# A change to a kernel

A Trainium2 kernel in raw Bass. Each change is traced through the code before it is run; then its result is given, and at the end why.

## The inputs

From the reference program:

~~~python
kernel_name = 'mk_adj_preln_d4_adj_r2_356be4'
~~~

The reference program's inputs, by name, type and shape:

~~~text
x: float32 [2048, 512]
adj: float32 [2048, 2048]
L0_gnn_W_seq: float32 [512, 512]
L0_gnn_a1: float32 [32]
L0_gnn_a2: float32 [32]
L0_gnn_W_out: float32 [512, 512]
L0_gnn_b_out: float32 [512]
L1_gnn_W: float32 [8, 512, 64]
L1_gnn_a1: float32 [8, 64]
L1_gnn_a2: float32 [8, 64]
L1_gnn_W1: float32 [256, 512]
L1_gnn_b1: float32 [256]
L1_gnn_W2: float32 [128, 256]
L1_gnn_b2: float32 [128]
L1_gnn_W3: float32 [256, 128]
L1_gnn_b3: float32 [256]
L1_gnn_W4: float32 [512, 256]
L1_gnn_b4: float32 [512]
L2_gnn_adj_scaling_factor: float32 []
L2_gnn_weight: float32 [512, 512]
L2_gnn_wgt_alpha: float32 []
L2_gnn_act_alpha: float32 []
L2_gnn_act_alpha2: float32 []
~~~

## The kernel

This version passes the check below. Parts that the changes do not touch are left out, as marked.

~~~python
from contextlib import ExitStack, contextmanager
import numpy as np
import concourse.bass as bass
from concourse import mybir
ALU = mybir.AluOpType
ACT = mybir.ActivationFunctionType
AXX = mybir.AxisListType.X
dt = mybir.dt
F32, F16, BF16, U8, I8, I32, FP8 = dt.float32, dt.float16, dt.bfloat16, dt.uint8, dt.int8, dt.int32, dt.float8e4
ds = bass.ds
P = 128
N, D = 2048, 512
NT = N // P
KT = D // P
CH = 4
NC = NT // CH
CW = CH * P
BANK = 512
MAGIC = 1.5 * 2.0 ** 23
EDGE = 64.0
VSCALE = 16.0
LO = 2048.0
EPS = 1e-5
# ... lines 24 to 30 left out
class Ring:
    def __init__(self, sem, depth):
        self.sem, self.depth = sem, depth
    def fill(self, eng):
        eng.sem_inc(self.sem, self.depth)
    def free(self, eng, t):
        eng.wait_ge(self.sem, t + 1)
    def over(self, eng, t):
        eng.wait_ge(self.sem, t + 1 + self.depth)
class Chain:
    def __init__(self, eng, sem, start=0):
        self.eng, self.sem, self.count = eng, sem, start
    def __call__(self, ins):
        ins.then_inc(self.sem, 1)
        self.count = self.count + 1
        self.eng.wait_ge(self.sem, self.count)
# ... lines 47 to 51 left out
def scope(nc, ctx):
    def sb(name, shape, dtype):
        return ctx.enter_context(nc.sbuf_tensor(name, shape, dtype))
    def pb(name, shape, dtype=F32):
        return ctx.enter_context(nc.psum_tensor(name, shape, dtype))
    def sem(name):
        SEMS.append(nc.alloc_semaphore(name))
# ... lines 59 to 196 stand in the diff
        act.wait_ge(s_var, 1)
        act.activation(k.sd[:], k.rv[:], ACT.Sqrt).then_inc(s_sd, 1)
        return
    dve.tensor_scalar(k.rv[:], k.mv[:, :, 1], EPS, None, ALU.add).then_inc(s_var, 1)
# ... lines 201 to 204 left out
def newton(dve, did, r, v, tmp):
    did(dve.tensor_tensor(tmp, r, r, ALU.mult))
    did(dve.tensor_tensor(tmp, tmp, v, ALU.mult))
    did(dve.tensor_scalar(tmp, tmp, -0.5, 1.5, ALU.mult, ALU.add))
    did(dve.tensor_tensor(r, r, tmp, ALU.mult))
LN_STEPS = 6
def project(nc, k, i):
    H = k.heads[i]
    with ExitStack() as ctx:
        sb, pb, sem = scope(nc, ctx)
        w = sb(f"pw{i}", [P, KT, D], F32)
        h = [sb(f"ph{i}_{s}", [P, D], F32) for s in range(2)]
        hT = [sb(f"phT{i}_{s}", [P, KT, CW], F32) for s in range(2)]
        hs = sb(f"phs{i}", [P, NC, KT], F32)
        hb = sb(f"phb{i}", [P, KT, P], F32)
        psT = [pb(f"ppsT{i}_{s}", [P, KT, P]) for s in range(2)]
        psV = [pb(f"ppsV{i}_{s}", [P, D]) for s in range(2)]
        psR = [pb(f"ppsR{i}_{s}", [P, CW]) for s in range(2)]
        w_in, s_var, s_sd, s_ln = (sem(f"p{n}{i}") for n in ("w_in", "var", "sd", "ln"))
        h_ready, v_ready, r_ready, m_ready = (sem(f"p{n}{i}") for n in ("h_ready", "v_ready", "r_ready", "m_ready"))
# ... lines 225 to 270 stand in the diff
            ln_finish(k, act, None, s_var, s_sd)
            act.wait_ge(s_ln, LN_STEPS)
            def norm_to(t, b):
# ... lines 274 to 276 left out
                act.activation(h[b][:], k.X[:, ds(t, 1), :].rearrange("p t n -> p (t n)"), ACT.Relu,
                               bias=k.nmr[:, ds(t, 1)], scale=k.rstd[:, ds(t, 1)]).then_inc(h_ready, 1)
            def values(t, b):
                act.wait_ge(v_ready, t + 1)
                act.activation(k.V[:, ds(t, 1), :].rearrange("p t n -> p (t n)"), psV[b][:], ACT.Copy).then_inc(v_taken.sem, 1)
            def degrees(t, s):
                act.wait_ge(s8_diag, t + 1)
                if not (isinstance(t, int) and t == 0):
                    act.wait_ge(deg_moved, t)
                passed(act, act_passed)
                act.activation(junk[:], S8[s][:].bitcast(FP8), ACT.Copy, accum_out=dsum[:]).then_inc(s8_deg, 1)
                act.wait_ge(s8_deg, t + 1)
                passed(act, act_passed)
                act.activation(k.deg[:, ds(t, 1)], dsum[:], ACT.Copy).then_inc(deg_moved, 1)
            def chunk(c):
                for s in range(CH):
# ... lines 293 to 328 stand in the diff
                for s in range(CH):
                    t = 4 * c + s
                    dve.wait_ge(t_done, t + 1)
# ... lines 332 to 380 stand in the diff
            def turn(c, s):
                t = 4 * c + s
                pe.wait_ge(h_ready, t + 1)
                hT_taken.free(pe, t)
                for f in range(KT):
                    last = pe.transpose(psT[s % 2][:, f, :], h[s % 2][:, f * P:(f + 1) * P], k.ident[:])
                last.then_inc(t_done, 1)
            def values(c, s, b):
                t = 4 * c + s
                hT_taken.over(pe, t)
                v_taken.free(pe, t)
                for f in range(KT):
                    last = pe.matmul(psV[s % 2][:], hT[b][:, f, s * P:(s + 1) * P], w[:, f, :], start=(f == 0), stop=(f == KT - 1))
                last.then_inc(v_ready, 1)
            for c in range(NC):
                b = c % 2
                turn(c, 0)
                for s in range(CH):
                    if s + 1 < CH:
# ... lines 400 to 417 stand in the diff
        sb, pb, sem = scope(nc, ctx)
        f4 = sb(f"f4_{i}", [P, N], F32)
        f2 = sb(f"f2_{i}", [64, N], F32)
        t0 = sb(f"ft_{i}", [H, N], F32)
        t1 = sb(f"fu_{i}", [H, N], F32)
        t2 = sb(f"fv_{i}", [H, N], F32)
# ... lines 424 to 429 stand in the diff
        def _(sp):
            sp.dma_start(k.a_dram[0:H, :], k.arow[0:H, :]).then_inc(s_o, 16)
            sp.wait_ge(s_o, 16)
        @block.gpsimd
        def _(pool):
            pool.memset(f4[:], 0.0).then_inc(s_z, 1)
            pool.memset(f2[:], 0.0).then_inc(s_z, 1)
        @block.vector
        def _(dve):
# ... lines 439 to 442 left out
            did(dve.tensor_scalar(t0[:], k.arow[0:H, :], mx[:, 0:1], 1.0 - SLOPE, ALU.add, ALU.mult))
            did(dve.tensor_scalar(t1[:], t0[:], 0.0, None, ALU.min))
            did(dve.tensor_scalar(t2[:], t0[:], -1.0, 0.0, ALU.mult, ALU.min))
# ... lines 446 to 451 stand in the diff
                dve.wait_ge(s_t, 2)
                dve.tensor_copy(k.rc[:, q, :, 0:H], ps4[:, :, 32 * q:32 * q + H])
                dve.tensor_scalar(k.cc[:, q, :, 0:H], ps4[:, :, 64 + 32 * q:64 + 32 * q + H], VSCALE, None, ALU.mult)
        @block.scalar
        def _(act):
            act.wait_ge(s_z, 1)
            act.wait_ge(s_d, 3)
            act.activation(f4[64:64 + H, :], k.brow[0:H, :], ACT.Exp, bias=mx[:, 1:2]).then_inc(s_e, 1)
            act.activation(f4[96:96 + H, :], k.brow[0:H, :], ACT.Exp, bias=mx[:, 2:3], scale=SLOPE).then_inc(s_e, 1)
            act.wait_ge(s_d, 6)
            act.activation(f4[0:H, :], t1[:], ACT.Exp).then_inc(s_e, 1)
            act.activation(f4[32:32 + H, :], t2[:], ACT.Exp).then_inc(s_e, 1)
        @block.tensor
        def _(pe):
            pe.wait_ge(s_b, 2)
# ... lines 467 to 472 stand in the diff
            last.then_inc(s_t, 1)
def attend(nc, k, i):
    H = k.heads[i]
# ... lines 476 to 484 left out
    with ExitStack() as ctx:
        sb, pb, sem = scope(nc, ctx)
# ... lines 487 to 490 left out
        S = 3 if len(cg) < G else 2
# ... lines 492 to 506 left out
        block = ctx.enter_context(nc.Block())
        def started(n, lag=0):
            return not isinstance(n, int) or n >= lag
        def running(n, lag=0):
# ... lines 511 to 711 left out
        sb, pb, sem = scope(nc, ctx)
        w = sb("wout", [P, KT, D], F32)
        bias = sb("bout", [P, D], F32)
# ... lines 715 to 718 left out
        psT = [pb(f"o_psT{s}", [P, KT, P]) for s in range(2)]
        psO = [pb(f"o_psO{s}", [P, D]) for s in range(2)]
        w_in, x_in, x_out = sem("o_w_in"), sem("o_x_in"), sem("o_x_out")
# ... lines 722 to 725 left out
        block = ctx.enter_context(nc.Block())
# ... lines 727 to 738 left out
            def tile(c, s, first):
                t = 4 * c + s
                if not (first and s < 2):
                    pool.wait_ge(t_done, t - 1)
                pool.tensor_copy(o[s % 2][:], k.V[:, ds(t, 1), :].rearrange("p t n -> p (t n)")).then_inc(o_copied, 1)
# ... lines 744 to 751 left out
            def turn(c, s):
                t = 4 * c + s
                pe.wait_ge(o_copied, t + 1)
                oT_taken.free(pe, t)
                for f in range(KT):
                    last = pe.transpose(psT[s % 2][:, f, :], o[s % 2][:, f * P:(f + 1) * P], k.ident[:])
                last.then_inc(t_done, 1)
# ... lines 759 to 768 left out
            def chunk(c):
                turn(c, 0)
                for s in range(CH):
                    if s + 1 < CH:
                        turn(c, s + 1)
                    product(c, s)
# ... lines 775 to 821 left out
def aggregate(dve, k, st_made):
    dve.wait_ge(st_made, NT)
    for t in range(NT):
        dve.bn_aggr(k.mv[:, t, :], k.bn6[:, t, :])
def finish1(nc, k):
    with ExitStack() as ctx:
        sb, pb, sem = scope(nc, ctx)
        w1 = sb("w1", [P, 4, 256], F32)
        w2 = sb("w2", [P, 2, P], F32)
# ... lines 831 to 834 left out
        st = [sb(f"m_st{s}", [P, D], F32) for s in range(2)]
# ... lines 836 to 842 left out
        psT = [pb(f"m_psT{s}", [P, KT, P]) for s in range(2)]
        psM = [pb(f"m_psM{s}", [P, CW]) for s in range(2)]
        psO = [pb(f"m_psO{s}", [P, D]) for s in range(CH)]
        w_in, x_in, st_made, x_made = sem("m_w_in"), sem("m_x_in"), sem("m_stats"), sem("m_x")
        steps, e_made, en_made, t_done = sem("m_steps"), sem("m_exp"), sem("m_enc"), sem("m_turned")
        layer, relu, p_done, z_made = sem("m_layer"), sem("m_relu"), sem("m_product"), sem("m_z")
        eT_made, at8_in = sem("m_eT_made"), sem("m_at8_in")
        block = ctx.enter_context(nc.Block())
# ... lines 851 to 970 left out
def support(nc, k):
    AHEAD = 2
    with ExitStack() as ctx:
        sb, pb, sem = scope(nc, ctx)
# ... lines 975 to 978 left out
        psT = [pb(f"q_psT{s}", [P, KT, 2 * P], BF16) for s in range(2)]
# ... lines 980 to 984 left out
        block = ctx.enter_context(nc.Block())
# ... lines 986 to 990 left out
        def exists(t):
            return not isinstance(t, int) or t < NT
        def before(t, lag):
            return not isinstance(t, int) or t >= lag
# ... lines 995 to 1012 left out
            def quantise(t, s):
                a = y[s % 2][:]
                did = Chain(dve, y_steps, 2 * t)
                dve.wait_ge(y_made, t + 1)
                did(dve.tensor_scalar(a, a, sc[:, 11:12], 1.0, ALU.mult, ALU.min))
                did(dve.tensor_scalar(a, a, 15.0, MAGIC, ALU.mult, ALU.add))
                dve.tensor_scalar(k.Q[:, ds(t, 1), :].rearrange("p t n -> p (t n)"), a, -MAGIC, None, ALU.add).then_inc(q_made, 1)
# ... lines 1020 to 1034 left out
            def chunk(c):
                for s in range(CH):
                    t = CH * c + s
                    pool.wait_ge(h_capped, t + 1)
                    passed(pool, pool_passed)
                    pool.tensor_scalar(h[s][:], h[s][:], 15.0, MAGIC, ALU.mult, ALU.add).then_inc(h_rounded, 1)
# ... lines 1041 to 1045 left out
            def norm(t, s):
                if before(t, CH):
                    act.wait_ge(x_ready, t - (CH - 1))
                    passed(act, act_passed)
                act.activation(h[s][:], k.X[:, ds(t, 1), :].rearrange("p t n -> p (t n)"), ACT.Relu,
                               bias=k.nmr[:, ds(t, 1)], scale=k.rstd[:, ds(t, 1)]).then_inc(h_ready, 1)
# ... lines 1052 to 1075 left out
        def _(pe):
# ... lines 1077 to 1083 left out
            def chunk(c):
# ... lines 1085 to 1098 left out
def propagate(nc, k):
    with ExitStack() as ctx:
        sb, pb, sem = scope(nc, ctx)
        S8 = sb("S8", [P, NT, N], U8)
# ... lines 1103 to 1106 left out
        dinv, dt_, dm, fac = (sb(f"l_{n}", [P, NT], F32) for n in ("dinv", "dtmp", "dzs", "dys"))
        zero_if = sb("l_guard", [P, NT], F32)
        ps = pb("l_ps", [P, 8, BANK])
        a_in = [sem(f"l_a_in{q}") for q in range(4)]
        names = ("deg_steps", "col", "prod", "stats", "ln", "sd", "z", "zhi", "zlo", "taken")
# ... lines 1112 to 1118 stand in the diff
                sp.dma_start(S8[:, 4 * q:4 * q + 4, :], k.s8_dram[q * CW:(q + 1) * CW, :].rearrange("(t p) n -> p t n", p=P)).then_inc(a_in[q], 16)
            with sp.Fori(0, NT) as t:
                sp.wait_ge(taken, 2 * NT + t + 1)
                sp.dma_start(k.out[ds(P * t, P), :], k.X[:, ds(t, 1), :].rearrange("p t n -> p (t n)")).then_inc(s_out, 16)
            sp.wait_ge(s_out, 16 * NT)
# ... lines 1124 to 1126 left out
        def _(pool):
            def columns(r, t, s, src, first):
                if not (first and s < 2):
                    pool.wait_ge(p_done, NT * r + t - 1)
                pool.tensor_copy(col[s % 2][:].bitcast(I32), src[:].bitcast(I32)[:, :, ds(t * 32, 32)]).then_inc(c_made, 1)
# ... lines 1132 to 1188 left out
        def _(dve):
# ... lines 1190 to 1192 left out
            dve.wait_ge(root, 1)
# ... lines 1194 to 1202 left out
            def residual(t):
                dve.wait_ge(p_done, t + 1)
                dve.scalar_tensor_tensor(k.X[:, t, :], ps[:, t % 8, :], k.scal[:, 7:8], k.X[:, t, :], ALU.mult, ALU.add).then_inc(taken, 1)
# ... lines 1206 to 1225 stand in the diff
                    dve.wait_ge(z_hi, t + 1)
                    dve.tensor_tensor(Z[:, t, 1, :], zf[t % CH][:], Z[:, t, 0, :], ALU.subtract).then_inc(z_lo, 1)
            for c in range(NC):
# ... lines 1229 to 1234 left out
            with every(dve, 0, NT, 2) as t:
                for s in range(2):
                    dve.wait_ge(p_done, NT + t + (s + 1))
                    dve.tensor_scalar(zf[s][:], ps[:, 4 * s, :], fac[:, ds(t + s, 1)], None, ALU.mult).then_inc(taken, 1)
                    dve.wait_ge(z_hi, NT + t + (s + 1))
                    dve.tensor_tensor(Y[:, ds(t + s, 1), 1, :].rearrange("p t n -> p (t n)"), zf[s][:],
                                      Y[:, ds(t + s, 1), 0, :].rearrange("p t n -> p (t n)"), ALU.subtract).then_inc(z_lo, 1)
# ... lines 1242 to 1250 left out
def program(nc, args, out):
    SEMS.clear()
    k = Kept()
    k.x, k.adj, k.w = args["x"], args["adj"], [args["W0"], args["W1"]]
# ... lines 1255 to 1258 left out
    k.s_adj, k.s_wgt, k.s_act, k.s_act2, k.w2 = args["s_adj"], args["s_wgt"], args["s_act"], args["s_act2"], args["w2"]
    k.out = out
    k.heads = (16, 8)
# ... lines 1262 to 1266 left out
    k.a8_dram = nc.dram_tensor("a8_dram", [N, N], U8, kind="Internal").ap()
    k.at8_dram = nc.dram_tensor("at8_dram", [P, NT, N], U8, kind="Internal").ap()
    k.s8_dram = nc.dram_tensor("s8_dram", [N, N], U8, kind="Internal").ap()
    k.x1_dram = nc.dram_tensor("x1_dram", [N, D], F32, kind="Internal").ap()
    k.a_dram = nc.dram_tensor("a_dram", [HM, N], F32, kind="Internal").ap()
    with ExitStack() as ctx:
        sb, pb, sem = scope(nc, ctx)
# ... lines 1274 to 1280 stand in the diff
        k.wq = sb("wq", [P, KT, D], BF16)
        k.wab = sb("wab", [P, 2, KT, 64], F32)
        k.scal = sb("scal", [P, 12], F32)
        k.bn6 = sb("bn6", [P, NT, 6], F32)
        k.mv = sb("mv", [P, NT, 2], F32)
        k.rv, k.sd, k.rstd, k.nmr = (sb(n, [P, NT], F32) for n in ("rv", "sd", "rstd", "nmr"))
        k.meanV = sb("meanV", [P, D], F32)
# ... lines 1288 to 1290 left out
        k.V = sb("V", [P, NT, D], F32)
        for i in range(2):
            with ExitStack() as rows:
                sr = scope(nc, rows)[0]
                k.X = sr(f"X_{i}", [P, NT, D], F32)
                k.arow, k.brow = sr(f"arow{i}", [HM, N], F32), sr(f"brow{i}", [HM, N], F32)
                if i == 0:
# ... lines 1298 to 1304 stand in the diff
        k.X = sb("X_2", [P, NT, D], F32)
        finish1(nc, k)
# ... lines 1307 to 1334 left out
~~~

## The check

Each version is built for the chip and then run in the instruction-level simulator with its race detector on. The run must end, and the outputs must be finite and agree with the reference within bounds. A version can fail by a data race, a semaphore race, a deadlock, NaN or inf, wrong values, a read of memory that it has not written, or a refusal by the build. The simulator fills memory that was never written with NaN and refuses most reads of bytes that still belong to an earlier tile.

## Change 1, to the kernel above

~~~diff
--- before.py
+++ after.py
@@ -59,138 +59,223 @@
         return SEMS[-1]
     return sb, pb, sem
 def prepare(nc, k):
+    H = k.heads[0]
     with ExitStack() as ctx:
         sb, pb, sem = scope(nc, ctx)
-        stage = [sb(f"stage{s}", [P, N], F32) for s in range(4)]
+        stage = [sb(f"stage{s}", [P, N], F32) for s in range(CH)]
+        ab = [sb(f"ab{s}", [P, N], BF16) for s in range(2)]
         a8 = [sb(f"a8_{s}", [P, N], U8) for s in range(2)]
-        wl = [sb(f"wl{i}", [P, KT, D], F32) for i in range(2)]
-        av = sb("av", [P, 4, D], F32)
-        prod = [sb(f"prod{b}", [P, KT, D], F32) for b in range(2)]
-        onesb = sb("onesb", [P, P], BF16)
-        adj_ps = pb("adj_ps", [P, 8, BANK])
-        adj_in = [sem(f"adj_in{s}") for s in range(4)]
+        w = sb("w0", [P, KT, D], F32)
+        av = sb("av0", [P, 2, D], F32)
+        prod = [k.V[:, NT - KT * (j + 1):NT - KT * j, :] for j in range(2)]
+        h = [sb(f"h0_{s}", [P, D], F32) for s in range(2)]
+        hT = [sb(f"hT0_{s}", [P, KT, P], F32) for s in range(2)]
+        ps_a = pb("adj_ps", [P, 2, NT, P], BF16)
+        psT = pb("h_ps", [P, KT, P])
+        psV = [pb(f"v_ps{s}", [P, D]) for s in range(2)]
+        psR = pb("r_ps", [P, P])
+        adj_in = [sem(f"adj_in{s}") for s in range(CH)]
         a8_out = [sem(f"a8_out{s}") for s in range(2)]
-        ready, setup = sem("consts_ready"), sem("consts_setup")
-        wl_in, sc_in, x_in, x_stat = sem("wl_in"), sem("sc_in"), sem("x_in"), sem("x_stat")
-        turned, made, cnt, emp = sem("adj_turned"), sem("a8_made"), sem("edges_counted"), sem("empty_made")
-        multiplied, folded = sem("w_multiplied"), sem("w_folded")
-        cleared = sem("wab_cleared")
-        taken = Ring(sem("adj_taken"), 2)
+        x_in = [sem(f"x_in{c}") for c in range(NC)]
+        consts, setup, cleared, wl_in, sc_in = (sem(f"s_{n}") for n in ("consts", "setup", "cleared", "wl_in", "sc_in"))
+        ab_made, a_turned, a_taken, a8_made = (sem(f"s_{n}") for n in ("ab_made", "adj_turned", "adj_taken", "a8_made"))
+        multiplied, folded = sem("s_multiplied"), sem("s_folded")
+        stats, stats_in, ln, sd_made = (sem(f"s_{n}") for n in ("stats", "stats_in", "ln", "sd"))
+        h_made, h_turned, hT_made, v_done, v_taken, r_done, r_taken = (
+            sem(f"s_{n}") for n in ("h", "h_turned", "hT", "v_done", "v_taken", "r_done", "r_taken"))
+        k.at8_out = sem("at8_out")
         block = ctx.enter_context(nc.Block())
         @block.sync
         def _(sp):
-            def tiles(c):
-                for s in range(CH):
-                    sp.wait_ge(turned, 4 * c + (s - 3))
-                    sp.wait_ge(made, 4 * c + (s - 3))
-                    sp.dma_start(stage[s][:], k.adj[ds(512 * c + 128 * s, P), :]).then_inc(adj_in[s], 16)
-            for s in range(4):
+            def tokens(c):
+                sp.dma_start(k.X[:, CH * c:CH * c + CH, :], k.x[CW * c:CW * c + CW, :].rearrange("(t p) n -> p t n", p=P)).then_inc(x_in[c], 16)
+            tokens(0)
+            sp.dma_start(w[:], k.w[0].rearrange("(k p) n -> p k n", p=P)).then_inc(wl_in, 16)
+            for j in range(2):
+                sp.dma_start(av[:, j, :], k.a[0][j].unsqueeze(0).to_broadcast([P, D])).then_inc(wl_in, 16)
+            for s in range(CH):
                 sp.dma_start(stage[s][:], k.adj[s * P:(s + 1) * P, :]).then_inc(adj_in[s], 16)
-            for i in range(2):
-                for j in range(2):
-                    sp.dma_start(av[:, 2 * i + j, :], k.a[i][j].unsqueeze(0).to_broadcast([P, D])).then_inc(wl_in, 16)
-            tiles(1)
-            sp.dma_start(wl[0][:], k.w[0].rearrange("(k p) n -> p k n", p=P)).then_inc(wl_in, 16)
-            sp.dma_start(wl[1][:], k.w[1].rearrange("(k p) n -> p k n", p=P)).then_inc(wl_in, 16)
-            sp.dma_start(k.X[:], k.x.rearrange("(t p) n -> p t n", p=P)).then_inc(x_in, 16)
+                if s:
+                    tokens(s)
             for i, ap in enumerate((k.s_adj, k.s_wgt, k.s_act, k.s_act2)):
                 sp.dma_start(k.scal[:, i:i + 1], ap.unsqueeze(0).to_broadcast([P, 1])).then_inc(sc_in, 16)
-            with sp.Fori(2, NC) as c:
-                tiles(c)
+            with sp.Fori(1, NC) as c:
+                for s in range(CH):
+                    sp.wait_ge(ab_made, 4 * c + (s - 3))
+                    sp.wait_ge(a8_made, 4 * c + (s - 3))
+                    sp.dma_start(stage[s][:], k.adj[ds(512 * c + 128 * s, P), :]).then_inc(adj_in[s], 16)
+            sp.wait_ge(sc_in, 64)
         @block.gpsimd
         def _(pool):
             pool.memset(k.ident[:], 0.0).then_inc(setup, 1)
             pool.memset(k.identb[:], 0.0).then_inc(setup, 1)
-            pool.memset(k.ones[:], 1.0).then_inc(ready, 1)
-            pool.memset(onesb[:], 1.0).then_inc(ready, 1)
+            pool.memset(k.ones[:], 1.0).then_inc(consts, 1)
             pool.wait_ge(setup, 2)
             for m in (k.ident, k.identb):
                 pool.affine_select(out=m[:], in_=m[:], compare_op=ALU.not_equal, fill=1.0, base=0,
-                                   pattern=[[-1, P]], channel_multiplier=1).then_inc(ready, 1)
+                                   pattern=[[-1, P]], channel_multiplier=1).then_inc(consts, 1)
+            pool.wait_ge(wl_in, 48)
+            pool.tensor_tensor(prod[1], w[:], av[:, 1, :].unsqueeze(1).to_broadcast([P, KT, D]), ALU.mult).then_inc(multiplied, 1)
             for c in range(NC):
                 for s in range(CH):
-                    pool.wait_ge(made, 4 * c + (s + 1))
-                    pool.dma_start(k.a8_dram[512 * c + 128 * s:512 * c + 128 * s + P, :], a8[s % 2][:]).then_inc(a8_out[s % 2], 16)
-                for v in ((), (0,), (1,), (2, 3))[c]:
-                    if v == 0:
-                        pool.wait_ge(wl_in, 96)
-                    if v >= 2:
-                        pool.wait_ge(folded, KT * (v - 1))
-                    pool.tensor_tensor(prod[v % 2][:], wl[v // 2][:], av[:, v, :].unsqueeze(1).to_broadcast([P, KT, D]),
-                                       ALU.mult).then_inc(multiplied, 1)
+                    pool.wait_ge(a8_made, CH * c + s + 1)
+                    pool.dma_start(k.a8_dram[CW * c + P * s:CW * c + P * (s + 1), :], a8[s % 2][:]).then_inc(a8_out[s % 2], 16)
+                pool.wait_ge(a_taken, CH * c + CH)
+                pool.dma_start(k.at8_dram[:, :, CW * c:CW * (c + 1)], k.AT8[:, :, CW * c:CW * (c + 1)]).then_inc(k.at8_out, 16)
             for s in range(2):
                 pool.wait_ge(a8_out[s], 16 * NT // 2)
-            pool.wait_ge(sc_in, 64)
+        @block.vector
+        def _(dve):
+            def statistics(t):
+                dve.wait_ge(x_in[t // CH], 16)
+                dve.bn_stats(k.bn6[:, t, :], k.X[:, t, :]).then_inc(stats, 1)
+            def for_pe(t):
+                dve.wait_ge(adj_in[t % CH], 16 * (t // CH) + 16)
+                if t >= 2:
+                    dve.wait_ge(a_turned, t - 1)
+                dve.tensor_copy(ab[t % 2][:], stage[t % CH][:]).then_inc(ab_made, 1)
+            def transposed(t):
+                dve.wait_ge(a_turned, t + 1)
+                dve.tensor_scalar(k.AT8[:, :, P * t:P * (t + 1)], ps_a[:, t % 2], EDGE, None, ALU.mult).then_inc(a_taken, 1)
+            def h_transposed(t):
+                dve.wait_ge(h_turned, t + 1)
+                if t >= 2:
+                    dve.wait_ge(r_done, t - 1)
+                dve.tensor_copy(hT[t % 2][:], psT[:]).then_inc(hT_made, 1)
+            def rows(t):
+                dve.wait_ge(r_done, t + 1)
+                dve.tensor_copy(k.arow[0:H, P * t:P * (t + 1)], psR[0:H, :])
+                dve.tensor_copy(k.brow[0:H, P * t:P * (t + 1)], psR[32:32 + H, :]).then_inc(r_taken, 1)
+            def norm(c):
+                chunk_norm(dve, k, c, stats, stats_in, Chain(dve, ln, CHUNK_LN * c), sd_made)
+            dve.memset(k.wab[:], 0.0).then_inc(cleared, 1)
+            for t in range(CH):
+                statistics(t)
+            norm(0)
+            dve.wait_ge(wl_in, 48)
+            dve.tensor_tensor(prod[0], w[:], av[:, 0, :].unsqueeze(1).to_broadcast([P, KT, D]), ALU.mult).then_inc(folded, 1)
+            h_transposed(0)
+            dve.wait_ge(folded, 1)
+            dve.wait_ge(cleared, 1)
+            fold(dve, k, 0, 0, prod[0]).then_inc(folded, 1)
+            for_pe(0)
+            dve.wait_ge(multiplied, 1)
+            fold(dve, k, 0, 1, prod[1]).then_inc(folded, 1)
+            for t in range(NT):
+                if t + 1 < NT:
+                    h_transposed(t + 1)
+                    for_pe(t + 1)
+                if t:
+                    rows(t - 1)
+                transposed(t)
+                c, s = divmod(t, CH)
+                if c + 1 < NC and s < 2:
+                    statistics(CH * (c + 1) + 2 * s)
+                    statistics(CH * (c + 1) + 2 * s + 1)
+                if c + 1 < NC and s == 1:
+                    norm(c + 1)
+            rows(NT - 1)
+            dve.wait_ge(a8_made, NT)
+            dve.tensor_scalar(k.ecol[:, 0:NT], k.rowcnt[:], 0.0, None, ALU.is_equal).then_inc(cleared, 1)
+            dve.wait_ge(cleared, 2)
+            dve.tensor_scalar(k.ecol[:, NT:2 * NT], k.ecol[:, 0:NT], -1.0, 1.0, ALU.mult, ALU.add)
         @block.scalar
         def _(act):
-            def tile(c, s, first):
-                act.wait_ge(adj_in[s], 16 * c + 16)
-                if not (first and s < 2):
-                    act.wait_ge(a8_out[s % 2], 32 * c + 16 * (s // 2))
-                act.activation(a8[s % 2][:], stage[s][:], ACT.Copy, scale=EDGE,
-                               accum_out=k.rowcnt[:, ds(4 * c + s, 1)]).then_inc(made, 1)
-            for s in range(CH):
-                tile(0, s, True)
-            with act.Fori(1, NC) as c:
-                for s in range(CH):
-                    tile(c, s, False)
+            def root(c):
+                cs = slice(CH * c, CH * c + CH)
+                act.wait_ge(ln, CHUNK_LN * c + 1)
+                act.activation(k.sd[:, cs], k.rv[:, cs], ACT.Sqrt).then_inc(sd_made, 1)
+                act.wait_ge(ln, CHUNK_LN * (c + 1))
+            def normed(t):
+                if t % CH == 0:
+                    root(t // CH)
+                if t >= 2:
+                    act.wait_ge(h_turned, t - 1)
+                act.activation(h[t % 2][:], k.X[:, t, :], ACT.Relu, bias=k.nmr[:, t:t + 1], scale=k.rstd[:, t:t + 1]).then_inc(h_made, 1)
+            def straight(t):
+                act.wait_ge(adj_in[t % CH], 16 * (t // CH) + 16)
+                if t >= 2:
+                    act.wait_ge(a8_out[t % 2], 16 * (t // 2))
+                act.activation(a8[t % 2][:], stage[t % CH][:], ACT.Copy, scale=EDGE, accum_out=k.rowcnt[:, t:t + 1]).then_inc(a8_made, 1)
+            def values(t):
+                act.wait_ge(v_done, t + 1)
+                act.activation(k.V[:, t, :], psV[t % 2][:], ACT.Copy).then_inc(v_taken, 1)
+            for t in range(2):
+                normed(t)
+            for t in range(NT):
+                if t + 2 < NT:
+                    normed(t + 2)
+                straight(t)
+                values(t)
         @block.tensor
         def _(pe):
-            pe.wait_ge(ready, 4)
-            with pe.Fori(0, NC) as c:
-                for s in range(CH):
-                    pe.wait_ge(adj_in[s], 16 * c + 16)
-                    taken.free(pe, 4 * c + s)
+            def exists(t):
+                return not isinstance(t, int) or t < NT
+            def before(t, lag):
+                return not isinstance(t, int) or t >= lag
+            def turn(t, s):
+                pe.wait_ge(h_made, t + 1)
+                if before(t, 1):
+                    pe.wait_ge(hT_made, t)
+                for f in range(KT):
+                    last = pe.transpose(psT[:, f, :], h[s % 2][:, f * P:(f + 1) * P], k.ident[:])
+                last.then_inc(h_turned, 1)
+            def chunk(c):
+                for s in range(CH):
+                    t = CH * c + s
+                    b = s % 2
+                    if exists(t + 1):
+                        turn(t + 1, s + 1)
+                    pe.wait_ge(hT_made, t + 1)
+                    if before(t, 2):
+                        pe.wait_ge(v_taken, t - 1)
+                    for f in range(KT):
+                        last = pe.matmul(psV[b][:], hT[b][:, f, :], w[:, f, :], start=(f == 0), stop=(f == KT - 1))
+                    last.then_inc(v_done, 1)
+                    pe.wait_ge(ab_made, t + 1)
+                    if before(t, 2):
+                        pe.wait_ge(a_taken, t - 1)
                     for j in range(NT):
-                        last = pe.transpose(adj_ps[:, (s % 2) * 4 + j // 4, (j % 4) * P:(j % 4 + 1) * P],
-                                            stage[s][:, j * P:(j + 1) * P], k.ident[:])
-                    last.then_inc(turned, 1)
-            taken.over(pe, NT - 1)
-            for q in range(NC):
-                for j in range(NT):
-                    last = pe.matmul(adj_ps[:, q, :], onesb[:], k.AT8[:, j, q * CW:(q + 1) * CW].bitcast(FP8),
-                                     start=(j == 0), stop=(j == NT - 1))
-                last.then_inc(cnt, 1)
-        @block.vector
-        def _(dve):
-            taken.fill(dve)
-            dve.memset(k.wab[:], 0.0).then_inc(cleared, 1)
-            def fold(c):
-                i, j = c // 2, c % 2
-                H = k.heads[i]
-                if c == 0:
-                    dve.wait_ge(cleared, 1)
-                dve.wait_ge(multiplied, c + 1)
-                for f in range(KT):
-                    dve.tensor_reduce(k.wab[:, i, f, 32 * j:32 * j + H],
-                                      prod[c % 2][:, f, :].rearrange("p (h d) -> p h d", h=H), AXX, ALU.add).then_inc(folded, 1)
-            for c in range(NC):
-                for s in range(CH):
-                    dve.wait_ge(turned, 4 * c + s + 1)
-                    dve.tensor_scalar(k.AT8[:, :, CW * c + P * s:CW * c + P * (s + 1)],
-                                      adj_ps[:, (s % 2) * 4:(s % 2) * 4 + 4, :].rearrange("p b (j r) -> p (b j) r", r=P),
-                                      EDGE, None, ALU.mult).then_inc(taken.sem, 1)
-                    if c >= 2:
-                        if c == 2 and s == 0:
-                            dve.wait_ge(x_in, 16)
-                        for t in range(2 * (CH * (c - 2) + s), 2 * (CH * (c - 2) + s) + 2):
-                            dve.bn_stats(k.bn6[:, t, :], k.X[:, t, :]).then_inc(x_stat, 1)
-                if c > 1:
-                    fold(c - 2)
-            aggregate(dve, k, x_stat)
-            fold(NC - 2)
-            fold(NC - 1)
-            for q in range(NC):
-                dve.wait_ge(cnt, q + 1)
-                dve.tensor_scalar(k.empty[:, q * CW:(q + 1) * CW], adj_ps[:, q, :], 0.0, EDGE, ALU.is_equal,
-                                  ALU.mult).then_inc(emp, 1)
-            dve.wait_ge(made, NT)
-            dve.tensor_scalar(k.ecol[:, 0:NT], k.rowcnt[:], 0.0, None, ALU.is_equal).then_inc(emp, 1)
-            dve.wait_ge(emp, NC + 1)
-            dve.tensor_scalar(k.ecol[:, NT:2 * NT], k.ecol[:, 0:NT], -1.0, 1.0, ALU.mult, ALU.add)
-def fill_empty(dve, k):
+                        last = pe.transpose(ps_a[:, b, j, :], ab[b][:, j * P:(j + 1) * P], k.identb[:])
+                    last.then_inc(a_turned, 1)
+                    if isinstance(t, int) and t == 0:
+                        pe.wait_ge(folded, 3)
+                    if before(t, 1):
+                        pe.wait_ge(r_taken, t)
+                    for f in range(KT):
+                        last = pe.matmul(psR[0:64, :], k.wab[:, 0, f, :], hT[b][:, f, :], start=(f == 0), stop=(f == KT - 1))
+                    last.then_inc(r_done, 1)
+            pe.wait_ge(consts, 3)
+            pe.wait_ge(wl_in, 48)
+            turn(0, 0)
+            chunk(0)
+            with pe.Fori(1, NC - 1) as c:
+                chunk(c)
+            chunk(NC - 1)
+CHUNK_LN = 7
+def chunk_norm(dve, k, c, stats, stats_in, did, sd_made, scale=None):
+    cs = slice(CH * c, CH * c + CH)
+    rs, nm = k.rstd[:, cs], k.nmr[:, cs]
+    dve.wait_ge(stats, CH * c + CH)
+    for t in range(CH * c, CH * c + CH):
+        last = dve.bn_aggr(k.mv[:, t, :], k.bn6[:, t, :])
+    last.then_inc(stats_in, 1)
+    dve.wait_ge(stats_in, c + 1)
+    did(dve.tensor_scalar(k.rv[:, cs], k.mv[:, cs, 1], EPS, None, ALU.add))
+    dve.wait_ge(sd_made, c + 1)
+    did(dve.reciprocal(rs, k.sd[:, cs]))
+    newton(dve, did, rs, k.rv[:, cs], k.sd[:, cs])
+    if scale is not None:
+        did(dve.tensor_tensor(rs, rs, scale, ALU.mult))
+    did(dve.scalar_tensor_tensor(nm, k.mv[:, cs, 0], -1.0, rs, ALU.mult, ALU.mult))
+def fold(dve, k, i, j, prod):
+    H = k.heads[i]
+    for f in range(KT):
+        last = dve.tensor_reduce(k.wab[:, i, f, 32 * j:32 * j + H], prod[:, f, :].rearrange("p (h d) -> p h d", h=H), AXX, ALU.add)
+    return last
+def fill_empty(dve, k, empty):
     a = k.AT8[:].bitcast(I32)
-    e = k.empty[:].bitcast(I32).unsqueeze(1).to_broadcast([P, NT, N // 4])
+    e = empty[:].bitcast(I32).unsqueeze(1).to_broadcast([P, NT, N // 4])
     return dve.tensor_tensor(a, a, e, ALU.bitwise_xor)
 def ln_finish(k, act, dve, s_var, s_sd, did=None):
     if act is not None:
@@ -225,46 +310,57 @@
         s_ms = sem(f"p_ms{i}")
         t_done = sem(f"p_turned{i}")
         hT_taken, v_taken, r_taken = Ring(sem(f"p_hT{i}"), 2), Ring(sem(f"p_v{i}"), 2), Ring(sem(f"p_r{i}"), 2)
-        if i == 0:
-            S8 = [sb(f"S8_{s}", [P, N], U8) for s in range(CH)]
-            I4 = sb("I4", [P, P], FP8)
-            junk = sb("junk", [P, N], BF16)
-            dsum = sb("dsum", [P, 1], F32)
-            s8_in, s8_out = ([sem(f"{n}{s}") for s in range(CH)] for n in ("s8_in", "s8_out"))
-            s8_sum, s8_diag, s8_deg, i4 = sem("s8_sum"), sem("s8_diag"), sem("s8_deg"), sem("i4")
-            at8_out, deg_moved = sem("at8_out"), sem("deg_moved")
-        else:
-            wt = sb("wt", [P, KT, D], F32)
-            sq = sb("wt_squares", [P, KT * D], F32)
-            st = sb("wstat", [P, 8], F32)
-            psW = pb("w_ps", [P, 2])
-            w2_in, wsum, wsq, wtot, wsteps, wroot = (sem(n) for n in ("w2_in", "w_sums", "w_squares", "w_totals", "w_steps", "w_root"))
-            wflat = wt[:].rearrange("p k n -> p (k n)")
+        S8 = [sb(f"S8_{s}", [P, N], U8) for s in range(CH)]
+        I4 = sb("I4", [P, P], FP8)
+        junk = sb("junk", [P, N], BF16)
+        dsum = sb("dsum", [P, 1], F32)
+        s8_in, s8_out = ([sem(f"{n}{s}") for s in range(CH)] for n in ("s8_in", "s8_out"))
+        s8_sum, s8_diag, s8_deg, i4 = sem("s8_sum"), sem("s8_diag"), sem("s8_deg"), sem("i4")
+        deg_moved = sem("deg_moved")
+        AT = [sb(f"AT_{s}", [P, N], U8) for s in range(CH)]
+        av = sb("av1", [P, 2, D], F32)
+        prod = sb("prod1", [P, KT, D], F32)
+        multiplied, cleared, av_in = sem("p_multiplied"), sem("p_cleared"), sem("p_av_in")
+        wt = sb("wt", [P, KT, D], F32)
+        sq = sb("wt_squares", [P, KT * D], BF16)
+        st = sb("wstat", [P, 8], F32)
+        psW = pb("w_ps", [P, 2])
+        w2_in, wsum, wsq, wtot, wsteps, wroot = (sem(n) for n in ("w2_in", "w_sums", "w_squares", "w_totals", "w_steps", "w_root"))
+        wflat = wt[:].rearrange("p k n -> p (k n)")
         act_passed = sem(f"p_act_passed{i}")
         block = ctx.enter_context(nc.Block())
         @block.sync
         def _(sp):
             sp.dma_start(w[:], k.w[i].rearrange("(k p) n -> p k n", p=P)).then_inc(w_in, 16)
-            if i == 0:
-                for s in range(CH):
-                    sp.dma_start(S8[s][:], k.a8_dram[s * P:(s + 1) * P, :]).then_inc(s8_in[s], 16)
-                sp.dma_start(k.at8_dram, k.AT8[:]).then_inc(at8_out, 16)
-                with sp.Fori(0, NC - 1) as c:
-                    for s in range(CH):
-                        sp.wait_ge(s8_diag, 4 * c + (s + 1))
-                        sp.dma_start(k.s8_dram[ds(CW * c + P * s, P), :], S8[s][:]).then_inc(s8_out[s], 16)
-                    for s in range(CH):
-                        sp.wait_ge(s8_out[s], 16 * c + 16)
-                        sp.wait_ge(s8_deg, 4 * c + (s + 1))
-                        sp.dma_start(S8[s][:], k.a8_dram[ds(CW * c + (CW + P * s), P), :]).then_inc(s8_in[s], 16)
-                for s in range(CH):
-                    sp.wait_ge(s8_diag, NT - CH + s + 1)
-                    sp.dma_start(k.s8_dram[N - CW + P * s:N - CW + P * (s + 1), :], S8[s][:]).then_inc(s8_out[s], 16)
-                for s in range(CH):
-                    sp.wait_ge(s8_out[s], 16 * NC)
-                sp.wait_ge(at8_out, 16)
-            else:
-                sp.dma_start(wt[:], k.w2.rearrange("(k p) n -> p k n", p=P)).then_inc(w2_in, 16)
+            for j in range(2):
+                sp.dma_start(av[:, j, :], k.a[i][j].unsqueeze(0).to_broadcast([P, D])).then_inc(av_in, 16)
+            sp.dma_start(wt[:], k.w2.rearrange("(k p) n -> p k n", p=P)).then_inc(w2_in, 16)
+            def both(c, s):
+                sp.dma_start(S8[s][:], k.a8_dram[ds(CW * c + P * s, P), :]).then_inc(s8_in[s], 16)
+                sp.dma_start(AT[s][:], k.at8_dram[:, ds(CH * c + s, 1), :].rearrange("p t n -> p (t n)")).then_inc(s8_in[s], 16)
+            for s in range(CH):
+                both(0, s)
+            with sp.Fori(0, NC - 1) as c:
+                for s in range(CH):
+                    sp.wait_ge(s8_diag, 4 * c + (s + 1))
+                    sp.dma_start(k.s8_dram[ds(CW * c + P * s, P), :], S8[s][:]).then_inc(s8_out[s], 16)
+                for s in range(CH):
+                    sp.wait_ge(s8_out[s], 16 * c + 16)
+                    sp.wait_ge(s8_deg, 4 * c + (s + 1))
+                    both(c + 1, s)
+            for s in range(CH):
+                sp.wait_ge(s8_diag, NT - CH + s + 1)
+                sp.dma_start(k.s8_dram[N - CW + P * s:N - CW + P * (s + 1), :], S8[s][:]).then_inc(s8_out[s], 16)
+            for s in range(CH):
+                sp.wait_ge(s8_out[s], 16 * NC)
+        @block.gpsimd
+        def _(pool):
+            pool.wait_ge(w_in, 16)
+            pool.wait_ge(av_in, 32)
+            for j in range(2):
+                if j:
+                    pool.wait_ge(cleared, 1)
+                pool.tensor_tensor(prod[:], w[:], av[:, j, :].unsqueeze(1).to_broadcast([P, KT, D]), ALU.mult).then_inc(multiplied, 1)
         @block.scalar
         def _(act):
             v_taken.fill(act)
@@ -293,36 +389,32 @@
                     t = CH * c + s
                     if not (isinstance(c, int) and c == NC - 1 and s >= 2):
                         norm_to(t + 2, s % 2)
-                    if i == 0 and not (isinstance(c, int) and c == 0 and s == 0):
+                    if not (isinstance(c, int) and c == 0 and s == 0):
                         degrees(t - 1, (s - 1) % CH)
                     values(t, s % 2)
             for t in range(2):
                 norm_to(t, t)
             for c in range(NC):
-                if i == 1 and c == 2:
+                if c == 2:
                     act.wait_ge(wsteps, 2)
                     act.activation(sq[:], wflat, ACT.Square, accum_out=st[:, 2:3]).then_inc(wsq, 1)
                 chunk(c)
-            if i == 1:
-                act.wait_ge(wsteps, 3)
-                act.activation(st[:, 4:5], st[:, 3:4], ACT.Sqrt).then_inc(wroot, 1)
-            if i == 0:
-                degrees(NT - 1, CH - 1)
+            degrees(NT - 1, CH - 1)
+            act.wait_ge(wsteps, 3)
+            act.activation(st[:, 4:5], st[:, 3:4], ACT.Sqrt).then_inc(wroot, 1)
         @block.vector
         def _(dve):
             hT_taken.fill(dve)
             r_taken.fill(dve)
             ln_finish(k, None, dve, s_var, s_sd, Chain(dve, s_ln))
-            if i == 0:
-                dve.tensor_scalar(I4[:], k.ident[:], 4.0, None, ALU.mult, saturate=False).then_inc(i4, 1)
-                dve.wait_ge(i4, 1)
+            dve.tensor_scalar(I4[:], k.ident[:], 4.0, None, ALU.mult, saturate=False).then_inc(i4, 1)
+            dve.wait_ge(i4, 1)
             def symmetric(c, s):
                 t = 4 * c + s
                 a = S8[s][:].bitcast(FP8)
                 b = S8[s][:, ds(t * P, P)].bitcast(FP8)
-                dve.wait_ge(s8_in[s], 16 * c + 16)
-                dve.tensor_tensor(a, a, k.AT8[:, ds(t, 1), :].rearrange("p t n -> p (t n)").bitcast(FP8), ALU.add,
-                                  saturate=False).then_inc(s8_sum, 1)
+                dve.wait_ge(s8_in[s], 32 * c + 32)
+                dve.tensor_tensor(a, a, AT[s][:].bitcast(FP8), ALU.add, saturate=False).then_inc(s8_sum, 1)
                 dve.wait_ge(s8_sum, t + 1)
                 dve.tensor_tensor(b, b, I4[:], ALU.add, saturate=False).then_inc(s8_diag, 1)
             def chunk(c, b):
@@ -332,49 +424,47 @@
                     if s == 0 and c >= 2:
                         dve.wait_ge(r_ready, c - 1)
                     dve.tensor_copy(hT[b][:, :, s * P:(s + 1) * P], psT[s % 2][:]).then_inc(hT_taken.sem, 1)
-                    if i == 0 and c + s:
+                    if c + s:
                         symmetric(*divmod(CH * c + s - 1, CH))
-                if i == 0 and c == NC - 1:
+                if c == 0:
+                    for j in range(2):
+                        dve.wait_ge(multiplied, j + 1)
+                        fold(dve, k, i, j, prod).then_inc(cleared, 1)
+                if c == NC - 1:
                     symmetric(c, CH - 1)
-                    dve.wait_ge(s8_diag, NT)
-                    dve.wait_ge(at8_out, 16)
-                    fill_empty(dve, k)
-                if i == 1:
-                    hT_taken.over(dve, 4 * c + 3)
-                    dve.tensor_reduce(hs[:, ds(c, 1), :].rearrange("p c k -> p (c k)"), hT[b][:], AXX, ALU.add).then_inc(s_ms, 1)
+                hT_taken.over(dve, 4 * c + 3)
+                dve.tensor_reduce(hs[:, ds(c, 1), :].rearrange("p c k -> p (c k)"), hT[b][:], AXX, ALU.add).then_inc(s_ms, 1)
                 dve.wait_ge(r_ready, c + 1)
                 dve.tensor_copy(k.arow[0:H, ds(CW * c, CW)], psR[b][0:H, :])
                 dve.tensor_copy(k.brow[0:H, ds(CW * c, CW)], psR[b][32:32 + H, :]).then_inc(r_taken.sem, 1)
-            if i == 1:
-                quantise = Chain(dve, wsteps)
-                dve.wait_ge(w2_in, 16)
-                dve.tensor_reduce(st[:, 0:1], wflat, AXX, ALU.add).then_inc(wsum, 1)
+            quantise = Chain(dve, wsteps)
+            dve.wait_ge(w2_in, 16)
+            dve.tensor_reduce(st[:, 0:1], wflat, AXX, ALU.add).then_inc(wsum, 1)
             for c in range(NC):
                 chunk(c, c % 2)
-                if i == 1 and c == 1:
+                if c == 1:
                     dve.wait_ge(wtot, 1)
                     quantise(dve.tensor_scalar(st[:, 1:2], psW[:, 0:1], 1.0 / (D * D), None, ALU.mult))
                     quantise(dve.tensor_scalar(wflat, wflat, st[:, 1:2], None, ALU.subtract))
-                if i == 1 and c == 3:
+                if c == 3:
                     dve.wait_ge(wtot, 2)
                     quantise(dve.tensor_scalar(st[:, 3:4], psW[:, 1:2], 1.0 / (D * D - 1), None, ALU.mult))
-            if i == 1:
-                dve.wait_ge(s_ms, NC)
-                dve.tensor_tensor(hs[:, 0:2, :], hs[:, 0:2, :], hs[:, 2:4, :], ALU.add).then_inc(s_ms, 1)
-                dve.wait_ge(s_ms, NC + 1)
-                dve.tensor_tensor(hs[:, 0, :], hs[:, 0, :], hs[:, 1, :], ALU.add).then_inc(s_ms, 1)
-                dve.wait_ge(s_ms, NC + 2)
-                for f in range(KT):
-                    dve.tensor_scalar(hb[:, f, :], k.ones[:], hs[:, 0, f:f + 1], 1.0 / N, ALU.mult, ALU.mult).then_inc(s_ms, 1)
-                dve.wait_ge(wroot, 1)
-                quantise(dve.reciprocal(st[:, 5:6], st[:, 4:5]))
-                quantise(dve.reciprocal(st[:, 6:7], k.scal[:, 1:2]))
-                quantise(dve.tensor_scalar(wflat, wflat, st[:, 5:6], st[:, 6:7], ALU.mult, ALU.mult))
-                quantise(dve.tensor_scalar(wflat, wflat, 1.0, -1.0, ALU.min, ALU.max))
-                quantise(dve.tensor_scalar(wflat, wflat, 7.0, MAGIC, ALU.mult, ALU.add))
-                quantise(dve.tensor_scalar(k.wq[:].rearrange("p k n -> p (k n)"), wflat, -MAGIC, None, ALU.add))
-                dve.wait_ge(m_ready, 1)
-                dve.tensor_copy(k.meanV[:], psV[0][:])
+            dve.wait_ge(s_ms, NC)
+            dve.tensor_tensor(hs[:, 0:2, :], hs[:, 0:2, :], hs[:, 2:4, :], ALU.add).then_inc(s_ms, 1)
+            dve.wait_ge(s_ms, NC + 1)
+            dve.tensor_tensor(hs[:, 0, :], hs[:, 0, :], hs[:, 1, :], ALU.add).then_inc(s_ms, 1)
+            dve.wait_ge(s_ms, NC + 2)
+            for f in range(KT):
+                dve.tensor_scalar(hb[:, f, :], k.ones[:], hs[:, 0, f:f + 1], 1.0 / N, ALU.mult, ALU.mult).then_inc(s_ms, 1)
+            dve.wait_ge(wroot, 1)
+            quantise(dve.reciprocal(st[:, 5:6], st[:, 4:5]))
+            quantise(dve.reciprocal(st[:, 6:7], k.scal[:, 1:2]))
+            quantise(dve.tensor_scalar(wflat, wflat, st[:, 5:6], st[:, 6:7], ALU.mult, ALU.mult))
+            quantise(dve.tensor_scalar(wflat, wflat, 1.0, -1.0, ALU.min, ALU.max))
+            quantise(dve.tensor_scalar(wflat, wflat, 7.0, MAGIC, ALU.mult, ALU.add))
+            quantise(dve.tensor_scalar(k.wq[:].rearrange("p k n -> p (k n)"), wflat, -MAGIC, None, ALU.add))
+            dve.wait_ge(m_ready, 1)
+            dve.tensor_copy(k.meanV[:], psV[0][:])
         @block.tensor
         def _(pe):
             pe.wait_ge(w_in, 16)
@@ -400,18 +490,19 @@
                         turn(c, s + 1)
                     values(c, s, b)
                 r_taken.free(pe, c)
+                if c == 0:
+                    pe.wait_ge(cleared, 2)
                 for f in range(KT):
                     last = pe.matmul(psR[b][0:64, :], k.wab[:, i, f, :], hT[b][:, f, :], start=(f == 0), stop=(f == KT - 1))
                 last.then_inc(r_ready, 1)
-                if i == 1 and c in (0, 2):
+                if c in (0, 2):
                     pe.wait_ge(wsum if c == 0 else wsq, 1)
                     pe.matmul(psW[:, c // 2:c // 2 + 1], k.ones[:], st[:, c:c + 1], start=True, stop=True).then_inc(wtot, 1)
-            if i == 1:
-                v_taken.over(pe, NT - 1)
-                pe.wait_ge(s_ms, NC + 2 + KT)
-                for f in range(KT):
-                    last = pe.matmul(psV[0][:], hb[:, f, :], w[:, f, :], start=(f == 0), stop=(f == KT - 1))
-                last.then_inc(m_ready, 1)
+            v_taken.over(pe, NT - 1)
+            pe.wait_ge(s_ms, NC + 2 + KT)
+            for f in range(KT):
+                last = pe.matmul(psV[0][:], hb[:, f, :], w[:, f, :], start=(f == 0), stop=(f == KT - 1))
+            last.then_inc(m_ready, 1)
 def factors(nc, k, i):
     H = k.heads[i]
     with ExitStack() as ctx:
@@ -424,6 +515,11 @@
         mx = sb(f"fm_{i}", [H, 4], F32)
         ps4 = pb(f"fps4_{i}", [P, NT, P])
         ps2 = pb(f"fps2_{i}", [P, NT, 64])
+        if i == 0:
+            empty = sb("empty", [P, N], U8)
+            marks = sb("marks", [P, NT, P], F32)
+            psE = pb("empty_ps", [P, 2, CW])
+            e_diag, e_done, e_made = sem("f_e_diag"), sem("f_e_done"), sem("f_e_made")
         s_d, s_e, s_z, s_t, s_o, s_b = (sem(f"f_{n}{i}") for n in ("dve", "exp", "zero", "turned", "out", "rows"))
         block = ctx.enter_context(nc.Block())
         @block.sync
@@ -446,6 +542,16 @@
             dve.wait_ge(s_z, 2)
             dve.tensor_copy(f2[0:H, :], k.brow[0:H, :]).then_inc(s_b, 1)
             dve.tensor_scalar(f2[32:32 + H, :], k.brow[0:H, :], -1.0, None, ALU.mult).then_inc(s_b, 1)
+            if i == 0:
+                for t in range(NT):
+                    last = dve.tensor_scalar(marks[:, t, :], k.ident[:], k.ecol[:, t:t + 1], None, ALU.mult)
+                last.then_inc(e_diag, 1)
+                for c in range(NC):
+                    dve.wait_ge(e_done, c + 1)
+                    dve.tensor_scalar(empty[:, CW * c:CW * (c + 1)], psE[:, c % 2, :], EDGE, None, ALU.mult).then_inc(e_made, 1)
+                dve.wait_ge(e_made, NC)
+                dve.wait_ge(k.at8_out, 16 * NC)
+                fill_empty(dve, k, empty)
             dve.wait_ge(s_t, 1)
             dve.tensor_copy(k.bc[:, :, :, 0:H], ps2[:].rearrange("p t (q r) -> p q t r", q=2)[:, :, :, 0:H])
             for q in range(2):
@@ -467,6 +573,13 @@
             for t in range(NT):
                 last = pe.transpose(ps2[:, t, :], f2[:, t * P:(t + 1) * P], k.ident[0:64, 0:64])
             last.then_inc(s_t, 1)
+            if i == 0:
+                pe.wait_ge(e_diag, 1)
+                for c in range(NC):
+                    if c >= 2:
+                        pe.wait_ge(e_made, c - 1)
+                    pe.matmul(psE[:, c % 2, :], k.ones[:], marks[:, CH * c:CH * c + CH, :].rearrange("p t n -> p (t n)"),
+                              start=True, stop=True).then_inc(e_done, 1)
             pe.wait_ge(s_e, 4)
             for t in range(NT):
                 last = pe.transpose(ps4[:, t, :], f4[:, t * P:(t + 1) * P], k.ident[:])
@@ -1112,7 +1225,7 @@
         deg_steps, c_made, p_done, stats, ln, sd_made, z_made, z_hi, z_lo, taken = (sem(f"l_{n}") for n in names)
         s_out, root, s_scal, stats_in, pe_passed = (sem(f"l_{n}") for n in ("out", "root", "scal", "stats_in", "pe_passed"))
         block = ctx.enter_context(nc.Block())
-        LNS = 8
+        LNS = CHUNK_LN + 1
         @block.sync
         def _(sp):
             for q in range(4):
@@ -1206,20 +1319,7 @@
                 dve.wait_ge(taken, t + 1)
                 dve.bn_stats(k.bn6[:, t, :], k.X[:, t, :]).then_inc(stats, 1)
             def norm(c):
-                did = Chain(dve, ln, LNS * c)
-                cs = slice(CH * c, CH * c + CH)
-                rs, nm = k.rstd[:, cs], k.nmr[:, cs]
-                dve.wait_ge(stats, CH * c + CH)
-                for t in range(CH * c, CH * c + CH):
-                    last = dve.bn_aggr(k.mv[:, t, :], k.bn6[:, t, :])
-                last.then_inc(stats_in, 1)
-                dve.wait_ge(stats_in, c + 1)
-                did(dve.tensor_scalar(k.rv[:, cs], k.mv[:, cs, 1], EPS, None, ALU.add))
-                dve.wait_ge(sd_made, c + 1)
-                did(dve.reciprocal(rs, k.sd[:, cs]))
-                newton(dve, did, rs, k.rv[:, cs], k.sd[:, cs])
-                did(dve.tensor_tensor(rs, rs, dm[:, cs], ALU.mult))
-                did(dve.scalar_tensor_tensor(nm, k.mv[:, cs, 0], -1.0, rs, ALU.mult, ALU.mult))
+                chunk_norm(dve, k, c, stats, stats_in, Chain(dve, ln, LNS * c), sd_made, dm[:, CH * c:CH * c + CH])
             def low(c):
                 for t in range(CH * c, CH * c + CH):
                     dve.wait_ge(z_made, t + 1)
@@ -1274,7 +1374,6 @@
         k.ident, k.ones = sb("ident", [P, P], F32), sb("ones", [P, P], F32)
         k.identb = sb("identb", [P, P], BF16)
         k.AT8 = sb("AT8", [P, NT, N], U8)
-        k.empty = sb("empty", [P, N], U8)
         k.ecol = sb("ecol", [P, 2 * NT], F32)
         k.rowcnt = sb("rowcnt", [P, NT], F32)
         k.deg = sb("deg", [P, NT], F32)
@@ -1298,7 +1397,7 @@
                     prepare(nc, k)
                 else:
                     finish0(nc, k)
-                project(nc, k, i)
+                    project(nc, k, i)
                 factors(nc, k, i)
             attend(nc, k, i)
         release(nc)
~~~

### Trace

1. Hunks in order.
- `prepare` is rewritten and absorbs layer 0's projection. New SBUF: `ab`, `w`, `av`, `h`, `hT`; `prod` aliases `k.V`. New PSUM: `ps_a`, `psT`, `psV`, `psR`. All its semaphores are new, with `k.at8_out`. `chunk_norm` and `fold` are added; `fill_empty` takes `empty`.
- `project` setup: both branches merged; `AT`, `av`, `prod`, `multiplied`, `cleared`, `av_in` added; `sq` becomes BF16; new `both` DMAs and a gpsimd block.
- `project` scalar: `degrees` and the `sq` steps are unconditional.
- `project` vector: `symmetric` reads `AT`; folds at c == 0; `fill_empty` removed.
- `project` tensor: `pe.wait_ge(cleared, 2)`.
- `factors` (three hunks): `empty`, `marks`, `psE`, `e_diag`, `e_done`, `e_made`.
- `propagate` (two hunks): `LNS = CHUNK_LN + 1`; `norm` calls `chunk_norm`.
- `program`: `k.empty` removed; `project` runs only for i == 1.

2. PSUM, 2 KiB banks. `prepare`: `ps_a` is 2×16×128×2 = 8192 B, 4 banks; `psT` 1, `psV` 2, `psR` 1; total 8. Half b of `ps_a` is 4096 B, banks 2b and 2b+1, so the halves share no bank. `project`: 2+2+2+1 = 7. `factors`: `ps4` 8192 B (4), `ps2` 4096 B (2), `psE` 4096 B (2); total 8. All fit.

3. SBUF in `prepare`. Persistent: `V` 32, `AT8` 32, `X` 32, `arow` and `brow` 16, `wq` 4, `wab` 2, `meanV` 2, small tensors about 3: 123 KiB. Local: `stage` 32, `ab` 8, `a8` 4, `w` 8, `av` 4, `h` 4, `hT` 4: 64. About 187 KiB against roughly 208. In `project`: `w` 8, `h` 4, `hT` 16, `hb` 2, `S8` 8, `junk` 4, `AT` 8, `av` 4, `prod` 8, `wt` 8, `sq` 4: 74, total about 197. `factors` for i == 0: five rows of 8 KiB, `marks` 8, `empty` 2: 50. Lines 1288 to 1290 (`rc`, `cc`, `bc` presumably among them) are left out, so these totals are lower bounds.

4. Chain count. `chunk_norm` calls `did` 1 + 1 + 4 + 1 = 7 times, 8 with `scale`; this equals `CHUNK_LN` = 7 and the old `LNS` = 8. `root(c)` waits `ln` ≥ 7c+1, then 7(c+1). The order of operations in `propagate` is unchanged.

5. Does the `prod` alias race with `values`? `prod[0]` = `V[:, 12:16]`, `prod[1]` = `V[:, 8:12]`. ACT writes `V[:, 8]` after `v_done` ≥ 9. PE passed `pe.wait_ge(folded, 3)` at t = 0 before issuing those matmuls. `folded`: 1 from the product, 2 and 3 from the folds, all on DVE. The third increment sits on the last reduce of the second fold, so the chain fold → `folded` → PE → `v_done` → ACT covers it.

6. Deadlock trace, start. DVE `norm(0)` needs `sd_made` 1; ACT `root(0)` needs `ln` 1: met. ACT `normed(0)`, `normed(1)` give `h_made` 2. PE `turn(0,0)` gives `h_turned` 1; DVE `h_transposed(0)` gives `hT_made` 1; PE `turn(1)` needs `hT_made` 1, then V matmul, `ab_made` 1 from `for_pe(0)`, then `folded` 3. After `h_transposed(0)`, DVE reaches the second fold without PE. ACT `normed(2)` needs `h_turned` 1. Start closes.

7. Middle. ACT at t = 2 runs `normed(4)` and `root(1)`, needing `ln` 8 from `norm(1)` at DVE t = 1. DVE t = 1 needs `h_turned` 3, `r_done` 1, `a_turned` 2. `h_turned` 3 is PE's `turn(2)` at t = 1, needing `h_made` 3 (ACT t = 0). `a_turned` 2 at PE t = 1 has no `v_taken` wait. While DVE waits for `sd_made` 2, ACT must finish `values(1)` (`v_done` 2, given at PE t = 1) and `straight(1)`; both are free. PE t = 2 `turn(3)` needs `hT_made` 3, made in DVE t = 1. For c = 1: DVE t = 5 needs `h_turned` 7, from PE t = 5, needing `h_made` 7 (ACT t = 4) and `v_taken` 4. ACT blocks only at t = 6. `for_pe(6)` needs `adj_in[2]` 32; SP issues tile 6 after `ab_made` and `a8_made` ≥ 3. No cycle.

8. Pool in the cycle? `straight(4)` waits `a8_out[0]` ≥ 32 (tiles 0, 2), stored before pool's `a_taken` ≥ 4 wait. `straight(6)` needs tile 4's store, behind that wait; `transposed(3)` needs only PE t = 3, and `transposed(3)` precedes DVE t = 5. Last: `a8_out` 128 each, `a_taken` 16, `r_taken` 15 for PE t = 15 from `rows(14)` at DVE t = 15, which precedes `transposed(15)` and needs `r_done` 15. It ends.

9. Buffer reuse in `prepare`. `hT[t%2]` is rewritten after `r_done` ≥ t−1, covering tile t−2's R matmuls; the Trainium skill, "TensorE: Matmul & The Clock Gate", states that matmuls end in program order, so the V matmuls are covered too. `psT`: `turn(t)` waits `hT_made` ≥ t. `psR`: `r_taken` ≥ t; the increment sits on the second copy, as in the passing `project`, both reads on one engine and `r_taken` after the later. `ab`: `a_turned` ≥ t−1. `h`: `h_turned` ≥ t−1. `stage`: both readers waited. `k.sd` chunk c is written by ACT after `ln` 7c+1. Columns of `wab` outside the folds come from the memset. `wl_in` is waited only at the full 48.

10. `k.at8_out`: four DMAs give 64, and no engine waits on it inside `prepare`. The waiter is `dve.wait_ge(k.at8_out, 16 * NC)` in `factors` i == 0, before `fill_empty` rewrites `AT8`. `factors` frees nothing the DMAs touch. `project` reads `at8_dram` later, after that wait. What happens when semaphores are released lies in lines left out. The `at8_dram` store has 128-partition × 16 runs of 512 B, 2048 descriptors, a modest count.

11. `project`. `s8_in[s]` gets two DMAs per chunk, waited at 32c+32. `AT[s]` is reloaded after `s8_deg` ≥ 4c+s+1, which follows `s8_diag`, which follows the `s8_sum` wait. `prod` second write waits `cleared` 1, on the last reduce of fold 0. DVE folds after chunk 0's copies and before `r_ready` 1; PE waits `cleared` 2; pool needs only DMAs and, for the second product, `cleared` 1. `at8_dram` holds the unfilled `AT8`, matching what the old `symmetric` read. `k.deg` is now written in layer 1; its readers in `propagate` are left out.

12. `factors`. `marks[p,t,n]` = ident × `ecol[p,t]`; the ones matmul gives `ecol[n,t]` at column 128t+n, times 64. The store into U8 `empty` follows the old `is_equal`×`EDGE` result 64. The old count summed `AT8` over partitions, which is row sums of `adj`, the same as `rowcnt`. `psE` reuse waits `e_made` ≥ c−1, reads wait `e_done`. PE's `ps4` transposes follow; DVE waits `s_t` afterwards without a cycle. BF16 staging of `adj` is exact if entries are 0 or 1; the input values are not printed.

13. Weighing. No wait cycle or unguarded reuse was found. The riskiest new access is the in-place rewrite of `AT8` against the stores from `prepare`, closed by `dve.wait_ge(k.at8_out, 16 * NC)`. The residual risks are semaphore handling across blocks and unseen SBUF space. The forecast is a pass.

Verdict before the run: it passes the check (chance of passing: 66 in 100).

### Result

The version passed the check.

## Why change 1 passed

A near version failed with a data race:

~~~text
PsumBankConflict: PSUM bank conflict (core 0): DVE READ(r_ps) and the earlier PE WRITE(r_ps) both use PSUM bank 7, partitions 0-31, and nothing orders them: the earlier instruction is PE instruction #44 and engine DVE is only synchronized with PE instructions through #36.
Prior Instruction I-661 :  PE Matmult out=[dt.float32@r_ps_set+128:[[256, 64], [1, 128]]] in=[dt.float32@hT0_1_set+384:[[512, 128], [1, 128]], dt.float32@wab_set+192:[[512, 128], [1, 64]]] start_tensor_calc=False stop_tensor_calc=True tile_size=(128, 64) tile_position=(0, 0)  update:S[s_r_done]++1
[cut]
~~~

From that version to this one:

~~~diff
--- before.py
+++ after.py
@@ -74,5 +74,5 @@
         psT = pb("h_ps", [P, KT, P])
         psV = [pb(f"v_ps{s}", [P, D]) for s in range(2)]
-        psR = pb("r_ps", [P, 2, P])
+        psR = pb("r_ps", [P, P])
         adj_in = [sem(f"adj_in{s}") for s in range(CH)]
         a8_out = [sem(f"a8_out{s}") for s in range(2)]
@@ -145,6 +145,6 @@
             def rows(t):
                 dve.wait_ge(r_done, t + 1)
-                dve.tensor_copy(k.arow[0:H, P * t:P * (t + 1)], psR[0:H, t % 2, :])
-                dve.tensor_copy(k.brow[0:H, P * t:P * (t + 1)], psR[32:32 + H, t % 2, :]).then_inc(r_taken, 1)
+                dve.tensor_copy(k.arow[0:H, P * t:P * (t + 1)], psR[0:H, :])
+                dve.tensor_copy(k.brow[0:H, P * t:P * (t + 1)], psR[32:32 + H, :]).then_inc(r_taken, 1)
             def norm(c):
                 chunk_norm(dve, k, c, stats, stats_in, Chain(dve, ln, CHUNK_LN * c), sd_made)
@@ -233,11 +233,4 @@
                         last = pe.matmul(psV[b][:], hT[b][:, f, :], w[:, f, :], start=(f == 0), stop=(f == KT - 1))
                     last.then_inc(v_done, 1)
-                    if isinstance(t, int) and t == 0:
-                        pe.wait_ge(folded, 3)
-                    if before(t, 2):
-                        pe.wait_ge(r_taken, t - 1)
-                    for f in range(KT):
-                        last = pe.matmul(psR[0:64, b, :], k.wab[:, 0, f, :], hT[b][:, f, :], start=(f == 0), stop=(f == KT - 1))
-                    last.then_inc(r_done, 1)
                     pe.wait_ge(ab_made, t + 1)
                     if before(t, 2):
@@ -246,4 +239,11 @@
                         last = pe.transpose(ps_a[:, b, j, :], ab[b][:, j * P:(j + 1) * P], k.identb[:])
                     last.then_inc(a_turned, 1)
+                    if isinstance(t, int) and t == 0:
+                        pe.wait_ge(folded, 3)
+                    if before(t, 1):
+                        pe.wait_ge(r_taken, t)
+                    for f in range(KT):
+                        last = pe.matmul(psR[0:64, :], k.wab[:, 0, f, :], hT[b][:, f, :], start=(f == 0), stop=(f == KT - 1))
+                    last.then_inc(r_done, 1)
             pe.wait_ge(consts, 3)
             pe.wait_ge(wl_in, 48)
~~~

The new `prepare` uses all eight PSUM banks (`ps_a` 4, `psT` 1, `psV` 2, `psR` 1), so `psR` has one bank, written by TensorE and read by VectorE for every tile. The Trainium skill, "PSUM — Partial Sum Buffer", gives the deciding rule: two engines on one bank and quadrant collide even at different columns, so the guard goes by bank, not by address.

Here `psR = pb("r_ps", [P, P])` is a single buffer. `pe.wait_ge(r_taken, t)` holds tile t's matmuls until `rows(t - 1)` has signalled from its `k.brow` copy, and `dve.wait_ge(r_done, t + 1)` holds the reads until the write ends. The two engines alternate strictly.

The near version had `[P, 2, P]`: 2×128×4 = 1024 B, both halves in bank 7. Its `pe.wait_ge(r_taken, t - 1)` under `before(t, 2)` guarded addresses only, and at t = 1 it did not wait at all. The message names I-661, writing `r_ps_set+128` from `hT0_1_set` and incrementing `s_r_done`: half 1. Counting transposes and matmuls, t = 0 ends at #32, `turn(2)` at #36 and tile 1's `psR` matmuls at #44, so the write is tile 1's. VectorE is synchronized through #36 after `h_transposed(2)`, so the read is `rows(0)` on half 0, whose `r_done` ≥ 1 covers tile 0 only. That page gives status 1004 and wrong reads for such an overlap on a chip (not run).

The trace in hindsight. Step 9 decided it, closing `psR` on "`r_taken` ≥ t"; step 2 had checked that the halves of `ps_a` share no bank.

Step 1 is false once: not all semaphores of `prepare` are new, since `adj_in` and `a8_out` carry over from the earlier version. Step 13 ranked the `AT8` rewrite riskiest; the near version broke at `psR`.

Steps 3, 10 and 11 rested on left-out lines, step 10 also on the unseen body of `release(nc)`, step 12 on `adj` being 0 or 1. The pass settles, for the check, that SBUF fits, that `k.at8_out` survives from `prepare` to `factors`, that `k.deg` arrives in time and that the BF16 `ab` staging stays within bounds.

To carry over. When a change double-buffers a PSUM tile between TensorE and VectorE, compute the bytes per half: halves inside one 2 KiB bank on the same quadrant are one buffer, and unless the read of tile t−1 itself waits for the write of tile t, the writer of tile t must wait for the read of tile t−1, not t−2.
